# A change to a kernel

A Trainium2 kernel in Tile for eight cores. Each change is traced through the code before it is run; then its result is given, and at the end why.

## The inputs

From the reference program:

~~~python
kernel_name = 'mk_flamingo_gated_d1_seqx_r8_5f47f2'
~~~

The reference program's inputs, by name, type and shape, before any split over the cores:

~~~text
x: bfloat16 [16, 128, 256]
ctx_1024: bfloat16 [16, 128, 128]
fside_BxSx2_0: bfloat16 [16, 128, 2]
g_xattn: bfloat16 [1]
g_ffn: bfloat16 [1]
L0_xattn_Wq: bfloat16 [256, 256]
L0_xattn_Wkv: bfloat16 [128, 512]
L0_xattn_Wout: bfloat16 [256, 256]
L0_xattn_bout: bfloat16 [256]
L0_ffn_Wg: bfloat16 [8, 256, 256]
L0_ffn_Wu: bfloat16 [8, 256, 256]
L0_ffn_Wd: bfloat16 [8, 256, 256]
L0_ffn_Ga: bfloat16 [2, 256, 64]
L0_ffn_Gb: bfloat16 [2, 64, 256]
L0_ffn_Ua: bfloat16 [2, 256, 64]
L0_ffn_Ub: bfloat16 [2, 64, 256]
L0_ffn_Da: bfloat16 [2, 256, 64]
L0_ffn_Db: bfloat16 [2, 64, 256]
L0_ffn_Wr: bfloat16 [256, 8]
L0_ffn_temperature: bfloat16 [1]
~~~

## The kernel

This version passes the check below.

~~~python
import math
import numpy as np
import concourse.bass as bass
import concourse.tile as tile
from concourse import mybir
from concourse.libnrt import PhysicalAddress, get_dma_mask_from_physical, logical_to_physical_core_id
from concourse.masks import make_identity
BF = mybir.dt.bfloat16
F32 = mybir.dt.float32
F16 = mybir.dt.float16
FR = mybir.dt.float32r
AL = mybir.AluOpType
AF = mybir.ActivationFunctionType
AX = mybir.AxisListType
ENG = mybir.EngineType
NB, S, D, C = 2, 128, 256, 128
H, HD = 32, 8
E, F, R = 8, 256, 64
LO = 0.5 - math.log(4.0 / 3.0)
HI = 0.5
NW = 4
SHIFT = 4.0
Z_MIN, Z_MAX = 0.01, 6.0e4
EORD = (2, 3, 4, 5, 6, 7, 0, 1)
CENTER = 1.0 / math.e
def input_shard_spec():
    b = ("core_a", "core_b", "hbm")
    return {
        "x": (b, None, None),
        "ctx_1024": (b, None, None),
        "fside_BxSx2_0": (b, None, None),
    }
def bc(ap, dim, n):
    sh = list(ap.shape)
    sh[dim] = n
    return ap.broadcast_to(sh)
class Sched:
    def __init__(self, bufs):
        self.ops, self.bufs, self.n_keys = [], dict(bufs), 0
    def op(self, eng, fn, alt=None):
        self.ops.append(dict(eng=eng, fn=fn, alt=alt))
    def order(self, order):
        seq = []
        for tok in order.split():
            o = self.ops[int(tok.rstrip("a"))]
            if tok.endswith("a"):
                o["eng"], o["fn"] = o["alt"]
            seq.append(o)
        assert len(seq) == len(self.ops)
        return seq
ORDER = """
2 0 4 3 15 5 19 6 20 1 10 8 23 7 124 9 11 31 24 125 21 13 130 12 22 25 14 17 131 36 16 38 37 26 28 126 18 29
39 128 32 27 33 30 34 127 56 129 35 44 57 132 58 65 45 49 133a 40 59 66a 60 46 61 134 41 47 67 68 42 62 138 50
48 43 63 135 136 92 64 137 140 69 93 146 139 142 141 101 148 94 182 143a 147 102 158 95 149 183 96 70 184 97
103 71 74 160 72 75 185 164 73 159 104 98 105 152 161 166 106 165 110 99 107 170 111 153 108 100 154 167 109
176 78 76 171 77 79 155 172 195 80 81 51 177 178 189 197 82 83 179 196 173a 201 114 84 191 115 113 112 85 190
117 52 198a 116 207 86 203 118 53 119 192 202 54 120 213 87 208 204a 55 121 209 88 122 215 123 210a 193 89a
199 194 219 214 144a 150 90 200 220 205 162 156a 91a 225 216 206 221 217 180a 174 226 230 186 168 222a 227 211
231 145 212 151 157 232 228 218 223 163 224 233 169 229 175 181 234 187 188
"""
def kernel(tc, ins, outs):
    nc = tc.nc
    out = outs[0]
    V, A, P, T, SY = nc.vector, nc.scalar, nc.gpsimd, nc.tensor, nc.sync
    x, ctx, pos = ins["x"], ins["ctx_1024"], ins["fside_BxSx2_0"]
    maskn = np.zeros((128, 4), np.float32)
    for p in range(128):
        maskn[p, (p % 32) // 8] = 1.0
    mask_dram = nc.inline_tensor(maskn, "headmask")
    from contextlib import ExitStack
    with ExitStack() as st:
        cp = st.enter_context(tc.tile_pool(name="consts", bufs=1))
        wp = st.enter_context(tc.tile_pool(name="work", bufs=2))
        pp = st.enter_context(tc.tile_pool(name="psum", bufs=1, space=bass.MemoryType.PSUM))
        NS = mybir.DependencyInfo(mybir.DependencyClass.NoSync, mybir.DependencyReason.SCHED_ONLY)
        acts, loads = [], [None]
        def load_set(name):
            i = A.preload_act_table_set(name)
            for o in acts:
                tc.add_manual_dep(i.ins, o.ins.name, NS, reason="act tables")
            acts.clear()
            loads[0] = i
        def act(*a, **kw):
            i = A.activation(*a, **kw)
            tc.add_manual_dep(i.ins, loads[0].ins.name, NS, reason="act tables")
            acts.append(i)
            return i
        def ct(shape, dt, name):
            return cp.tile(shape, dt, name=name)
        xb = ct([128, NB, D], BF, "xb")
        cb = ct([128, NB, C], BF, "cb")
        ps = ct([128, NB, 2], BF, "ps")
        mask = ct([128, 4], F32, "mask")
        wq = ct([128, 2, D], BF, "wq")
        wkv = ct([128, 2 * D], BF, "wkv")
        wo = ct([128, 2, D], BF, "wo")
        bo = ct([1, D], BF, "bo")
        gx = ct([128, 1], BF, "gx")
        gf = ct([128, 1], BF, "gf")
        tp = ct([128, 1], BF, "tp")
        wr = ct([128, 2, E], BF, "wr")
        wgu = ct([128, E, 2, 2, F], BF, "wgu")
        wd = ct([128, E, 2, D], BF, "wd")
        la = ct([128, 2, 2, 2 * R], BF, "la")
        lbz = ct([128, 2, 2, F], BF, "lbz")
        da = ct([128, 2, 2, R], BF, "da")
        dbz = ct([128, 2, 2, D], BF, "dbz")
        A.dma_start(out=xb[:], in_=x.rearrange("b s d -> s b d"))
        SY.dma_start(out=ps[:], in_=pos.rearrange("b s p -> s b p"))
        SY.dma_start(out=cb[:], in_=ctx.rearrange("b s c -> s b c"))
        SY.dma_start(out=wkv[:], in_=ins["L0_xattn_Wkv"][:, :])
        SY.dma_start(out=wq[:], in_=ins["L0_xattn_Wq"].rearrange("(k p) d -> p k d", p=128))
        SY.dma_start(out=mask[:], in_=mask_dram[:, :])
        SY.dma_start(out=wo[:], in_=ins["L0_xattn_Wout"].rearrange("(k p) d -> p k d", p=128))
        SY.dma_start(out=wr[:], in_=ins["L0_ffn_Wr"].rearrange("(k p) e -> p k e", p=128))
        for l in range(2):
            SY.dma_start(out=la[:, l, :, 0:R], in_=ins["L0_ffn_Ga"][l].rearrange("(k p) r -> p k r", p=128))
            SY.dma_start(out=la[:, l, :, R : 2 * R], in_=ins["L0_ffn_Ua"][l].rearrange("(k p) r -> p k r", p=128))
            SY.dma_start(out=da[:, l], in_=ins["L0_ffn_Da"][l].rearrange("(k p) r -> p k r", p=128))
        SY.dma_start(out=lbz[0:R, :, 0], in_=ins["L0_ffn_Gb"].rearrange("l r f -> r l f"))
        SY.dma_start(out=lbz[R : 2 * R, :, 1], in_=ins["L0_ffn_Ub"].rearrange("l r f -> r l f"))
        SY.dma_start(out=dbz[0:R, :, 0], in_=ins["L0_ffn_Db"].rearrange("l r f -> r l f"))
        SY.dma_start(out=dbz[R : 2 * R, :, 1], in_=ins["L0_ffn_Db"].rearrange("l r f -> r l f"))
        for e0, e1 in ((0, 2), (2, 4), (4, 6), (6, 8)):
            sl = slice(e0, e1)
            for y, nm in ((0, "L0_ffn_Wg"), (1, "L0_ffn_Wu")):
                SY.dma_start(
                    out=wgu[:, sl, :, y].rearrange("p e k f -> p (e k) f"),
                    in_=ins[nm][sl].rearrange("e (k p) f -> p (e k) f", p=128),
                )
            SY.dma_start(out=wd[:, sl], in_=ins["L0_ffn_Wd"][sl].rearrange("e (k p) f -> p e k f", p=128))
        ms = tc.manual_schedule(engines={ENG.PE, ENG.Activation, ENG.DVE, ENG.Pool})
        st.enter_context(ms)
        pl_cm = tc.tile_pool(name="lgp", bufs=1, space=bass.MemoryType.PSUM)
        pl = pl_cm.__enter__()
        ident = ct([128, 128], BF, "ident")
        make_identity(nc, ident[:])
        P.dma_start(out=gx[:], in_=bc(ins["g_xattn"][:].unsqueeze(0), 0, 128))
        P.dma_start(out=gf[:], in_=bc(ins["g_ffn"][:].unsqueeze(0), 0, 128))
        P.dma_start(out=tp[:], in_=bc(ins["L0_ffn_temperature"][:].unsqueeze(0), 0, 128))
        P.dma_start(out=bo[:], in_=ins["L0_xattn_bout"][:].unsqueeze(0))
        load_set("silu_and_others")
        onesb = ct([128, 128], BF, "onesb")
        V.memset(onesb[:], 1.0)
        def keep_warm(dst):
            T.matmul(dst, lhsT=onesb[:], rhs=bc(onesb[:].unsqueeze(1), 1, 4), start=True, stop=True)
        wmt = pp.tile([128, 4, 128], F32, name="wmt", tag="mm", bufs=4)
        for _ in range(7):
            keep_warm(wmt[:])
        epow = ct([128, 1], F32, "epow")
        V.memset(epow[:], -0.5)
        shb = ct([128, 1], F32, "shb")
        V.memset(shb[:], -SHIFT)
        hcb = ct([128, 1], F32, "hcb")
        V.memset(hcb[:], 0.5 - CENTER)
        efb = ct([128, E], F32, "efb")
        V.memset(efb[:], math.exp(-1.0 / 0.3))
        vm = ct([128, NB, 8, 160], F16, "vm")
        V.memset(vm[:], 0.0)
        om = ct([128, 160], F16, "om")
        V.memset(om[:], 0.0)
        V.memset(om[:].rearrange("p (j c) -> p j c", c=40)[:, :, 0:HD], 1.0)
        identf = ct([128, 128], F32, "identf")
        identh = ct([128, 128], F16, "identh")
        identr = ct([128, 128], FR, "identr")
        V.tensor_copy(out=identh[:], in_=ident[:])
        V.tensor_copy(out=identf[:], in_=ident[:])
        V.tensor_copy(out=identr[:], in_=ident[:])
        def moments(src):
            stt = wp.tile([128, 6], F32, name="st", tag="st")
            V.bn_stats(out=stt[:], in_=src)
            mv = wp.tile([128, 2], F32, name="mv", tag="mv", bufs=4)
            V.bn_aggr(out=mv[:], in_=stt[:])
            ve = wp.tile([128, 1], F32, name="ve", tag="ve")
            V.tensor_scalar(out=ve[:], in0=mv[:, 1:2], scalar1=1e-5, scalar2=None, op0=AL.add)
            return mv, ve
        def invstd(mve):
            mv, ve = mve
            rs = wp.tile([128, 1], F32, name="rs", tag="rs", bufs=4)
            P.tensor_tensor(out=rs[:], in0=ve[:], in1=epow[:], op=AL.pow)
            return mv, rs
        xT = ct([128, 2, NB * S], F16, "xT")
        xns = {}
        def ln1(b, mr):
            mv, rs = mr
            xn = wp.tile([128, D], F16, name="xn", tag="xn")
            V.tensor_scalar(out=xn[:], in0=xb[:, b], scalar1=mv[:, 0:1], scalar2=rs[:], op0=AL.subtract, op1=AL.mult)
            xns[b] = xn
        qT = ct([128, 2, NB * S], F16, "qT")
        kT = ct([128, 2, NB * S], F16, "kT")
        kM = ct([128, NB, 2, 4, S], F16, "kM")
        x2T = ct([128, 2, NB * S], BF, "x2T")
        def qk_tile(b):
            if b == 0:
                return pl.tile([128, 2, 2, S], F32, name="qk0", tag="lg", bufs=2)
            return pp.tile([128, 2, 2, S], F32, name="qk1", tag="mm", bufs=4)
        def k_mm(b):
            bs = slice(b * S, (b + 1) * S)
            qk = qk_tile(b)
            for a, w in ((0, wkv), (1, wkr)):
                for g in range(2):
                    T.matmul(qk[:, a, g], lhsT=w[:, g * 128 : (g + 1) * 128], rhs=cT[:, bs], start=True, stop=True)
            return qk
        def q_mm(b):
            bs = slice(b * S, (b + 1) * S)
            xtp = pp.tile([128, 2, 128], F16, name="xtp", tag="mm", bufs=4)
            for k in range(2):
                T.transpose(xtp[:, k], xns[b][:, k * 128 : (k + 1) * 128], identh[:])
            act(out=xT[:, :, bs], in_=xtp[:], func=AF.Copy)
        def q_mm2(b, qk):
            bs = slice(b * S, (b + 1) * S)
            for a, w in ((0, wq), (1, wqr)):
                for g in range(2):
                    for k in range(2):
                        T.matmul(qk[:, a, g], lhsT=w[:, k, g * 128 : (g + 1) * 128], rhs=xT[:, k, bs], start=k == 0, stop=k == 1)
            return qk
        def rope(b, qk, dst):
            bs = slice(b * S, (b + 1) * S)
            t1 = wp.tile([128, 2, S], F32, name="t1", tag="t1")
            t2 = wp.tile([128, 2, S], F32, name="t2", tag="t2")
            V.tensor_tensor(out=t1[:], in0=qk[:, 0], in1=bc(tabs[:, b, 0].unsqueeze(1), 1, 2), op=AL.mult)
            V.tensor_tensor(out=t2[:], in0=qk[:, 1], in1=bc(tabs[:, b, 1].unsqueeze(1), 1, 2), op=AL.mult)
            V.tensor_tensor(out=dst[:, :, bs], in0=t1[:], in1=t2[:], op=AL.add)
        def masks(b, js, eng):
            bs = slice(b * S, (b + 1) * S)
            for j in js:
                if eng is A:
                    act(out=kM[:, b, :, j], in_=kT[:, :, bs], func=AF.Copy, scale=mask[:, j : j + 1])
                else:
                    V.tensor_scalar(out=kM[:, b, :, j], in0=kT[:, :, bs], scalar1=mask[:, j : j + 1], scalar2=None, op0=AL.mult)
        tabs = ct([128, NB, 2, S], F32, "tabs")
        def tables(b):
            tab = pp.tile([128, 2, S], F32, name="tab", tag="mm", bufs=4)
            for a in range(2):
                T.matmul(tab[:, a], lhsT=cs[:, a, b], rhs=identr[:], start=True, stop=True)
            act(out=tabs[:, b], in_=tab[:], func=AF.Copy)
        def v_mm(b):
            bs = slice(b * S, (b + 1) * S)
            vp = pp.tile([128, D], F32, name="vp", tag="mm", bufs=4)
            T.matmul(vp[:], lhsT=cT[:, bs], rhs=wkv[:, D : 2 * D], start=True, stop=True)
            A.activation(
                out=vm[:, b].rearrange("p g (j c) -> p g j c", c=40)[:, :, :, 0:HD],
                in_=vp[:].rearrange("p (g j d) -> p g j d", j=4, d=HD),
                func=AF.Copy,
            )
        u = ct([128, 2, NB, 2, 2, 2], F32, "u")
        ur = ct([128, 2, NB, 2, 2, 2], F32, "ur")
        MG = 1.5 * 2.0**23
        for f, fr in ((0, 1.0), (1, 0.01)):
            for i, sgn in ((0, -1.0), (1, 1.0)):
                V.tensor_scalar(out=u[:, 1, :, :, f, i], in0=ps[:], scalar1=sgn * fr / (2 * math.pi), scalar2=None, op0=AL.mult)
        V.tensor_scalar(out=u[:, 0], in0=u[:, 1], scalar1=0.25, scalar2=None, op0=AL.add)
        V.tensor_scalar(out=ur[:], in0=u[:], scalar1=MG, scalar2=MG, op0=AL.add, op1=AL.subtract)
        V.tensor_tensor(out=u[:], in0=u[:], in1=ur[:], op=AL.subtract)
        cs = ct([128, 2, NB, 128], FR, "cs")
        act(
            out=cs[:].rearrange("p a b (h r) -> p (a b) h r", r=8),
            in_=bc(u[:].rearrange("p a b c d e -> p (a b) (c d e)").unsqueeze(2), 2, 16),
            func=AF.Sin,
            scale=2 * math.pi,
        )
        wqr = ct([128, 2, D], BF, "wqr")
        wkr = ct([128, D], BF, "wkr")
        ctp = pp.tile([128, NB, 128], BF, name="ctp", tag="mm", bufs=4)
        for b in range(NB):
            T.transpose(ctp[:, b], cb[:, b], ident[:])
        cT = ct([128, NB * S], BF, "cT")
        A.activation(out=wkr[:, 0:D:2], in_=wkv[:, 1:D:2], func=AF.Copy)
        act(out=cT[:], in_=ctp[:].rearrange("p b s -> p (b s)"), func=AF.Copy)
        m0 = moments(xb[:, 0])
        m0 = invstd(m0)
        V.tensor_copy(out=wkr[:, 1:D:2], in_=wkv[:, 0:D:2])
        m1 = invstd(moments(xb[:, 1]))
        ln1(0, m0)
        P.tensor_copy(out=wqr[:, :, 0:D:2], in_=wq[:, :, 1:D:2])
        P.tensor_copy(out=wqr[:, :, 1:D:2], in_=wq[:, :, 0:D:2])
        tables(0)
        kq = k_mm(0)
        v_mm(0)
        q_mm(0)
        qq = q_mm2(0, qk_tile(0))
        rope(0, kq, kT)
        ln1(1, m1)
        masks(0, (0, 1), V)
        tgx = ct([128, 1], F32, "tgx")
        tgf = ct([128, 1], F32, "tgf")
        itp = ct([128, 1], F32, "itp")
        tpf = ct([128, 1], F32, "tpf")
        act(out=tgx[:], in_=gx[:], func=AF.Tanh)
        act(out=tgf[:], in_=gf[:], func=AF.Tanh)
        load_set("natural_log_exp_and_others")
        masks(0, (2, 3), A)
        tables(1)
        kq1 = k_mm(1)
        q_mm(1)
        qq1 = qk_tile(1)
        for _ in range(4):
            keep_warm(qq1[:].rearrange("p a b c -> p (a b) c"))
        rope(0, qq, qT)
        wof = ct([128, 2, D], FR, "wof")
        P.tensor_copy(out=wof[:], in_=wo[:])
        wrf = ct([128, 2, E], F32, "wrf")
        wrp_t = []
        x1 = ct([128, NB, D], F32, "x1")
        sc = 1.0 / math.sqrt(HD)
        pT = ct([128, NB, H, S], F16, "pT")
        fin = ct([128, NB, D], BF, "fin")
        wbs = ct([128, NB, E, S], BF, "wbs")
        MERGED = ()
        SCALED = (0,)
        tl, sbs = {}, {}
        rzt = ct([128, NB * 2, S], F32, "rzt")
        zok = ct([128, NB * 2, S], BF, "zok")
        sd = Sched({"mm": 4, "lg": 2, "gu": 4})
        def op(eng, cost, fn, r=(), w=(), alloc=None, tail=0.0, at=0.0, chain=None, alt=None):
            sd.op(eng, fn, alt=(alt[0], alt[2]) if alt else None)
        pools = {}
        def ps_tile(key, tag, shape, dt=F32):
            if tag == "gu" and "gu" not in pools:
                pl_cm.__exit__(None, None, None)
                pools["gu"] = st.enter_context(tc.tile_pool(name="gup", bufs=1, space=bass.MemoryType.PSUM, reuse_waits="tile"))
            pool = {"gu": pools.get("gu"), "lg": pl}.get(tag, pp)
            tl[key] = pool.tile(shape, dt, name=tag + "_t", tag=tag, bufs=sd.bufs[tag])
            return tl[key]
        def sb(key, shape, dt=F32):
            if key not in sbs:
                sbs[key] = ct(shape, dt, key)
            tl[key] = sbs[key]
            return tl[key]
        def copy_op(dve, act_, dst, src, r, w, tail=0.0):
            op("DVE", dve, lambda: V.tensor_copy(out=dst(), in_=src()), r=r, w=w, tail=tail, alt=("ACT", act_, lambda: A.activation(out=dst(), in_=src(), func=AF.Copy)))
        def logits(b, g, ih):
            bs = slice(b * S, (b + 1) * S)
            k = "lg%d%d%d" % (b, g, ih)
            def mm():
                lg = ps_tile(k, "lg", [128, 2, 4, S])
                for j in range(4):
                    for ii in range(2):
                        i = ih * 2 + ii
                        rows = slice(32 * i, 32 * i + 32)
                        T.matmul(lg[:, ii, j], lhsT=kM[rows, b, g, j], rhs=qT[rows, g, bs], start=True, stop=True)
            h0 = g * 16 + ih * 8
            def ex():
                A.activation(out=pT[:, b, h0 : h0 + 8], in_=tl[k][:].rearrange("p i j s -> p (i j) s"), func=AF.Exp, scale=sc, bias=shb[:])
            op("PE", 0.02 if (b, g, ih) == (0, 0, 1) else 0.34, mm, r=["kM%d" % b, "qT%d" % b], w=[k], alloc=("lg", k))
            op("ACT", 1.0, ex, r=[k, "set1"], w=["pT%d%d%d" % (b, g, ih)])
        av_mm = {}
        def values(b, g):
            k = "ot%d%d" % (b, g)
            def mm():
                ot = ps_tile(k, "mm", [128, 2, S])
                for z in (1, 0):
                    for j in range(4):
                        for i in range(4):
                            rows = slice(32 * i, 32 * i + 32)
                            co = slice(32 * j, 32 * j + 32)
                            wts = om[:, co] if z else vm[:, b, g * 4 + i, co]
                            T.matmul(ot[rows, z], lhsT=wts, rhs=pT[:, b, g * 16 + i * 4 + j], start=j == 0, stop=j == 3)
            av_mm[b, g] = mm
            op("PE", 0.64, mm, r=["pT%d%d0" % (b, g), "pT%d%d1" % (b, g), "vm%d" % b], w=[k], alloc=("mm", k))
            rk = "rz%d%d" % (b, g)
            if b == 0:
                op("DVE", 0.87, lambda: V.reciprocal(out=rzt[:, b * 2 + g], in_=tl[k][:, 1]), r=[k], w=[rk])
            else:
                lk = "lz%d%d" % (b, g)
                op("ACT", 0.16, lambda: A.activation(out=sb(lk, [128, S])[:], in_=tl[k][:, 1], func=AF.Ln), r=[k, "set1"], w=[lk])
                op("ACT", 0.20, lambda: A.activation(out=rzt[:, b * 2 + g], in_=tl[lk][:], func=AF.Exp, scale=-1.0), r=[lk, "set1"], w=[rk])
            def nm():
                if "oT%d" % b not in tl:
                    sb("oT%d" % b, [128, 2, S], FR)
                V.tensor_tensor(out=tl["oT%d" % b][:, g], in0=tl[k][:, 0], in1=rzt[:, b * 2 + g], op=AL.mult)
            op("DVE", 0.20, nm, r=[k, rk], w=["oT%d%d" % (b, g)])
        def post(b):
            bs = slice(b * S, (b + 1) * S)
            K = lambda n: n + str(b)
            def wout():
                ap = ps_tile(K("ap"), "mm", [128, 4, 128])
                ap = ap[:, 0:2].rearrange("p a b -> p (a b)")
                T.matmul(ap, lhsT=onesb[0:1, :], rhs=bo[:], start=True, stop=False)
                for k in range(2):
                    T.matmul(ap, lhsT=tl[K("oT")][:, k], rhs=wof[:, k], start=False, stop=k == 1)
            op("PE", 0.66, wout, r=["oT%d0" % b, "oT%d1" % b, "wof"], w=[K("ap")], alloc=("mm", K("ap")))
            op("DVE", 0.40, lambda: V.scalar_tensor_tensor(out=x1[:, b], in0=tl[K("ap")][:, 0:2].rearrange("p a b -> p (a b)"), scalar=tgx[:], in1=xb[:, b], op0=AL.mult, op1=AL.add), r=[K("ap")], w=[K("x1")])
            op("DVE", 0.335, lambda: V.bn_stats(out=sb(K("st2"), [128, 6])[:], in_=x1[:, b]), r=[K("x1")], w=[K("st2")])
            op("DVE", 0.075, lambda: V.bn_aggr(out=sb(K("mv2"), [128, 2])[:], in_=tl[K("st2")][:]), r=[K("st2")], w=[K("mv2")])
            op("DVE", 0.07, lambda: V.tensor_scalar(out=sb(K("ve2"), [128, 1])[:], in0=tl[K("mv2")][:, 1:2], scalar1=1e-5, scalar2=None, op0=AL.add), r=[K("mv2")], w=[K("ve2")])
            op("POOL", 0.505, lambda: P.tensor_tensor(out=sb(K("rs2"), [128, 1])[:], in0=tl[K("ve2")][:], in1=epow[:], op=AL.pow), r=[K("ve2")], w=[K("rs2")])
            op("DVE", 0.323, lambda: V.tensor_scalar(out=sb(K("xn2"), [128, D], BF)[:], in0=x1[:, b], scalar1=tl[K("mv2")][:, 0:1], scalar2=tl[K("rs2")][:], op0=AL.subtract, op1=AL.mult), r=[K("x1"), K("mv2"), K("rs2")], w=[K("xn2")])
            def xt():
                t = ps_tile(K("xtp2"), "gu" if b == 0 else "mm", [128, 2, 128], BF)
                for k in range(2):
                    T.transpose(t[:, k], tl[K("xn2")][:, k * 128 : (k + 1) * 128], ident[:])
            op("PE", 0.13, xt, r=[K("xn2"), "exps"], w=[K("xtp2")], alloc=("gu" if b == 0 else "mm", K("xtp2")))
            copy_op(0.20, 0.27, lambda: x2T[:, :, bs], lambda: tl[K("xtp2")][:], [K("xtp2")], [K("x2T")])
            def x1t():
                t = ps_tile(K("x1p"), "mm", [128, 2, 128])
                for k in range(2):
                    T.transpose(t[:, k], x1[:, b, k * 128 : (k + 1) * 128], identf[:])
            op("PE", 0.33, x1t, r=[K("x1")], w=[K("x1p")], alloc=("mm", K("x1p")))
            copy_op(0.33, 0.27, lambda: sb(K("x1T"), [128, 2, 128])[:], lambda: tl[K("x1p")][:], [K("x1p")], [K("x1T")])
            def rmm():
                rp = ps_tile(K("rp"), "gu" if b == 0 else "mm", [128, 4, 128])
                for k in range(2):
                    T.matmul(rp[:, 0, 0:E], lhsT=tl[K("x1T")][:, k], rhs=wrf[:, k], start=k == 0, stop=k == 1)
            op("PE", 0.42, rmm, r=[K("x1T"), "wrf", "exps"], w=[K("rp")], alloc=("gu" if b == 0 else "mm", K("rp")))
            sc8 = lambda n: sb(K(n), [128, E])
            sc1 = lambda n: sb(K(n), [128, 1])
            t = lambda n: tl[K(n)]
            op("DVE", 0.13, lambda: V.tensor_scalar(out=sc1("srt")[:], in0=t("rs2")[:], scalar1=itp[:], scalar2=0.5, op0=AL.mult, op1=AL.mult), r=[K("rs2"), "itp"], w=[K("srt")])
            op("ACT", 0.15, lambda: A.activation(out=sc8("lr")[:], in_=t("rp")[:, 0, 0:E], func=AF.Tanh, scale=t("srt")[:]), r=[K("rp"), K("srt"), "set2"], w=[K("lr")])
            op("DVE", 0.075, lambda: V.tensor_scalar(out=sc8("sg")[:], in0=t("lr")[:], scalar1=0.5, scalar2=0.5, op0=AL.mult, op1=AL.add), r=[K("lr")], w=[K("sg")])
            op("DVE", 0.075, lambda: V.tensor_scalar(out=sc8("di")[:], in0=t("sg")[:], scalar1=CENTER, scalar2=None, op0=AL.subtract), r=[K("sg")], w=[K("di")])
            op("DVE", 0.08, lambda: V.scalar_tensor_tensor(out=sc8("da")[:], in0=t("di")[:], scalar=-1.0, in1=t("di")[:], op0=AL.mult, op1=AL.max), r=[K("di")], w=[K("da")])
            op("POOL", 1.62, lambda: P.tensor_tensor(out=sc8("fb")[:], in0=efb[:], in1=t("da")[:], op=AL.pow), r=[K("da")], w=[K("fb")])
            op("DVE", 0.075, lambda: V.tensor_scalar(out=sc8("z0")[:], in0=t("sg")[:], scalar1=LO, scalar2=None, op0=AL.is_ge), r=[K("sg")], w=[K("z0")])
            op("DVE", 0.08, lambda: V.scalar_tensor_tensor(out=sc8("z1")[:], in0=t("sg")[:], scalar=HI, in1=t("z0")[:], op0=AL.is_le, op1=AL.mult), r=[K("sg"), K("z0")], w=[K("z1")])
            op("DVE", 0.08, lambda: V.tensor_tensor(out=sc8("ew")[:], in0=t("fb")[:], in1=t("fb")[:], op=AL.mult), r=[K("fb")], w=[K("ew")])
            op("DVE", 0.08, lambda: V.tensor_tensor(out=sc8("z2")[:], in0=t("z1")[:], in1=t("fb")[:], op=AL.mult), r=[K("fb"), K("z1")], w=[K("z2")])
            op("DVE", 0.08, lambda: V.max(out=sc8("m8")[:], in_=t("fb")[:]), r=[K("fb")], w=[K("m8")])
            op("DVE", 0.02, lambda: V.memset(t("m8")[:, 2:8], -1.0), w=[K("m8")])
            op("DVE", 0.08, lambda: V.scalar_tensor_tensor(out=sc8("w0")[:], in0=t("ew")[:], scalar=1.0, in1=t("z2")[:], op0=AL.mult, op1=AL.mult, accum_out=sc1("ws")[:]), r=[K("ew"), K("z2")], w=[K("w0"), K("ws")])
            op("DVE", 0.08, lambda: V.match_replace(out=sc8("re")[:], in_to_replace=t("m8")[:], in_values=t("fb")[:], imm_value=0.0), r=[K("m8"), K("fb")], w=[K("re")])
            op("DVE", 0.08, lambda: V.tensor_tensor(out=sc8("rf")[:], in0=t("fb")[:], in1=t("re")[:], op=AL.subtract), r=[K("re"), K("fb")], w=[K("rf")])
            op("DVE", 0.07, lambda: V.tensor_scalar(out=sc1("no")[:], in0=t("ws")[:], scalar1=1e-8, scalar2=None, op0=AL.is_lt), r=[K("ws")], w=[K("no")])
            op("DVE", 0.14, lambda: V.scalar_tensor_tensor(out=sc8("w1")[:], in0=t("rf")[:], scalar=t("no")[:], in1=t("w0")[:], op0=AL.mult, op1=AL.add, accum_out=sc1("dn")[:]), r=[K("rf"), K("no"), K("w0")], w=[K("w1"), K("dn")])
            op("DVE", 0.07, lambda: V.tensor_scalar(out=sc1("dm")[:], in0=t("dn")[:], scalar1=1e-8, scalar2=None, op0=AL.max), r=[K("dn")], w=[K("dm")])
            op("DVE", 0.075, lambda: V.reciprocal(out=sc1("dr")[:], in_=t("dm")[:]), r=[K("dm")], w=[K("dr")])
            op("DVE", 0.19, lambda: V.tensor_scalar(out=sb(K("wn"), [128, E], BF if b in SCALED else F32)[:], in0=t("w1")[:], scalar1=t("dr")[:], scalar2=tgf[:], op0=AL.mult, op1=AL.mult), r=[K("w1"), K("dr")], w=[K("wn")], tail=(14.5, 12.0)[b])
            if b in SCALED:
                for eh in (0, 1):
                    def wbm(eh=eh):
                        wbp = ps_tile(K("wbp%d" % eh), "mm", [128, 4, S])
                        for n, ee in enumerate(EORD[eh * 4 : eh * 4 + 4]):
                            T.matmul(wbp[:, n], lhsT=bc(t("wn")[:, ee : ee + 1], 1, 128), rhs=ident[:], start=True, stop=True)
                    op("PE", 0.26, wbm, r=[K("wn")], w=[K("wbp%d" % eh)], alloc=("mm", K("wbp%d" % eh)))
                    copy_op(0.60, 0.48, lambda eh=eh: wbs[:, b, eh * 4 : eh * 4 + 4], lambda eh=eh: t("wbp%d" % eh)[:], [K("wbp%d" % eh)], ["wb%d%d" % (b, eh)], tail=(14.5, 12.0)[b])
        P.memset(lbz[0:R, :, 1], 0.0)
        P.memset(lbz[R : 2 * R, :, 0], 0.0)
        P.memset(dbz[0:R, :, 1], 0.0)
        P.memset(dbz[R : 2 * R, :, 0], 0.0)
        def fold(l):
            K = lambda n: n + str(l)
            def ft():
                t = ps_tile(K("ltp"), "mm", [128, 3, 128], BF)
                for k in range(2):
                    T.transpose(t[:, k], la[:, l, k], ident[:])
                T.transpose(t[:, 2], da[:, l].rearrange("p k r -> p (k r)"), ident[:])
            op("PE", 0.22, ft, w=[K("ltp")], alloc=("mm", K("ltp")), at=17.3)
            copy_op(0.27, 0.38, lambda: sb(K("lT"), [128, 3, 128], BF)[:], lambda: tl[K("ltp")][:], [K("ltp")], [K("lT")])
            for k in range(3):
                wk = K("wf%d" % k)
                def fm(k=k, wk=wk):
                    t = ps_tile(wk, "mm", [128, 2, F])
                    if k < 2 and l not in MERGED:
                        T.matmul(t[:], lhsT=tl[K("lT")][:, k], rhs=lbz[:, l], start=True, stop=True)
                    elif k < 2:
                        T.matmul(t[:], lhsT=tl[K("lT")][:, k], rhs=lbz[:, l], start=True, stop=False)
                        T.matmul(t[:], lhsT=ident[:], rhs=wgu[:, l, k], start=False, stop=True)
                    else:
                        for kk in range(2):
                            T.matmul(t[:, kk], lhsT=tl[K("lT")][:, 2], rhs=dbz[:, l, kk], start=True, stop=True)
                dst = wgu[:, l, k] if k < 2 else wd[:, l]
                op("PE", 0.62 if k < 2 and l in MERGED else 0.35, fm, r=[K("lT")], w=[wk], alloc=("mm", wk), at=18.5)
                if k < 2 and l in MERGED:
                    copy_op(0.60, 0.48, lambda dst=dst: dst, lambda wk=wk: tl[wk][:], [wk], ["wgu%d%d" % (l, k)])
                else:
                    op("DVE", 0.60, lambda dst=dst, wk=wk: V.tensor_tensor(out=dst, in0=tl[wk][:], in1=dst, op=AL.add), r=[wk], w=["wgu%d%d" % (l, k) if k < 2 else "wd%d" % l], at=20.3 if k < 2 else 21.2)
        fins = []
        def ffn(b):
            bs = slice(b * S, (b + 1) * S)
            for n in range(E):
                e = EORD[n]
                gk, sk, ak, mk = ("%s%d%d" % (x, b, n) for x in ("gu", "sl", "a2", "md"))
                def gu(n=n, e=e, gk=gk):
                    t = ps_tile(gk, "gu", [128, 2, 2, S])
                    for y in range(2):
                        for ft in range(2):
                            fs = slice(ft * 128, (ft + 1) * 128)
                            for k in range(2):
                                T.matmul(t[:, y, ft], lhsT=wgu[:, e, k, y, fs], rhs=x2T[:, k, bs], start=k == 0, stop=k == 1)
                op("PE", 0.53, gu, r=["x2T%d" % b, "exps", "wgu%d0" % e, "wgu%d1" % e], w=[gk], alloc=("gu", gk), chain="gu%d" % b, tail=15.0 if (b, n) == (0, 7) else 0.0)
                op("ACT", 0.265, lambda gk=gk, sk=sk: A.activation(out=sb(sk, [128, 2, S], BF)[:], in_=tl[gk][:, 0], func=AF.Silu), r=[gk, "set2"], w=[sk])
                if (b, n) < (1, 6):
                    uk = "up%d%d" % (b, n)
                    op("ACT", 0.265, lambda gk=gk, uk=uk: A.activation(out=sb(uk, [128, 2, S], BF)[:], in_=tl[gk][:, 1], func=AF.Copy), r=[gk], w=[uk])
                    def a2(eng, sk=sk, uk=uk, ak=ak):
                        eng.tensor_tensor(out=sb(ak, [128, 2, S], BF)[:], in0=tl[sk][:], in1=tl[uk][:], op=AL.mult)
                    op("DVE", 0.20, lambda a2=a2: a2(V), r=[sk, uk], w=[ak], alt=("POOL", 0.62, lambda a2=a2: a2(P)))
                else:
                    op("DVE", 0.335, lambda gk=gk, sk=sk, ak=ak: V.tensor_tensor(out=sb(ak, [128, 2, S], BF)[:], in0=tl[sk][:], in1=tl[gk][:, 1], op=AL.mult), r=[gk, sk], w=[ak])
                if b in SCALED:
                    def md(eng, n=n, ak=ak, mk=mk):
                        eng.tensor_tensor(out=sb(mk, [128, 2, S], BF)[:], in0=tl[ak][:], in1=bc(wbs[:, b, n].unsqueeze(1), 1, 2), op=AL.mult)
                    op("DVE", 0.20, lambda md=md: md(V), r=[ak, "wb%d%d" % (b, n // 4)], w=[mk], alt=("POOL", 0.62, lambda md=md: md(P)))
                    def dn(n=n, e=e, mk=mk):
                        if n == 0:
                            ps_tile("fp%d" % b, "mm", [128, D])
                        for ft in range(2):
                            T.matmul(tl["fp%d" % b][:], lhsT=tl[mk][:, ft], rhs=wd[:, e, ft], start=n == 0 and ft == 0, stop=n == E - 1 and ft == 1)
                    op("PE", 0.26, dn, r=[mk, "wd%d" % e], w=["fp%d" % b], alloc=("mm", "fp%d" % b) if n == 0 else None)
                    continue
                fk, ck = "fp%d%d" % (b, n), "acc%d" % b
                ftag = "mm"
                def dn(e=e, ak=ak, fk=fk, ftag=ftag):
                    t = ps_tile(fk, ftag, [128, D])
                    for ft in range(2):
                        T.matmul(t[:], lhsT=tl[ak][:, ft], rhs=wd[:, e, ft], start=ft == 0, stop=ft == 1)
                op("PE", 0.26, dn, r=[ak, "wd%d" % e], w=[fk], alloc=(ftag, fk))
                def acc(n=n, e=e, fk=fk, ck=ck):
                    prev = x1[:, b] if n == 0 else tl[ck][:]
                    dst = fin[:, b] if n == E - 1 else sb(ck, [128, D])[:]
                    V.scalar_tensor_tensor(out=dst, in0=tl[fk][:], scalar=tl["wn%d" % b][:, e : e + 1], in1=prev, op0=AL.mult, op1=AL.add)
                if n == E - 1:
                    fins.append(len(sd.ops))
                op("DVE", 0.40, acc, r=[fk, "wn%d" % b, "x1%d" % b], w=[ck], tail=8.0 if n == E - 1 else 0.0)
            if b in SCALED:
                fins.append(len(sd.ops))
                op("DVE", 0.34, lambda: V.tensor_tensor(out=fin[:, b], in0=tl["fp%d" % b][:], in1=x1[:, b], op=AL.add), r=["fp%d" % b, "x1%d" % b], w=["fin%d" % b], tail=8.0)
        def rope_ops(b, qk, dst, qkey, dkey):
            bs = slice(b * S, (b + 1) * S)
            for a in range(2):
                op("DVE", 0.335, lambda a=a: V.tensor_tensor(out=sb(dkey + "t%d" % a, [128, 2, S])[:], in0=qk()[:, a], in1=bc(tabs[:, b, a].unsqueeze(1), 1, 2), op=AL.mult), r=[qkey], w=[dkey + "t%d" % a])
            op("DVE", 0.335, lambda: V.tensor_tensor(out=dst[:, :, bs], in0=tl[dkey + "t0"][:], in1=tl[dkey + "t1"][:], op=AL.add), r=[dkey + "t0", dkey + "t1"], w=[dkey])
        logits(0, 0, 0)
        logits(0, 0, 1)
        rope_ops(1, lambda: kq1, kT, "qk1k", "kT1")
        for j in range(4):
            op("DVE", 0.20, lambda j=j: V.tensor_scalar(out=kM[:, 1, :, j], in0=kT[:, :, S : 2 * S], scalar1=mask[:, j : j + 1], scalar2=None, op0=AL.mult), r=["kT1", "kM1"], w=["kM1_%d" % j])
        op("PE", 0.53, lambda: q_mm2(1, qq1), w=["qk1q"], at=17.6)
        rope_ops(1, lambda: qq1, qT, "qk1q", "qT1")
        def vp1_mm():
            t = ps_tile("vp1", "mm", [128, 4, 128])
            for _ in range(NW):
                keep_warm(t[:])
            T.matmul(t[:, 0:2].rearrange("p a b -> p (a b)"), lhsT=cT[:, S : 2 * S], rhs=wkv[:, D : 2 * D], start=True, stop=True)
        op("PE", 1.25, vp1_mm, w=["vp1"], alloc=("mm", "vp1"))
        op("ACT", 0.265, lambda: A.activation(out=vm[:, 1].rearrange("p g (j c) -> p g j c", c=40)[:, :, :, 0:HD], in_=tl["vp1"][:, 0:2].rearrange("p a b -> p (a b)").rearrange("p (g j d) -> p g j d", j=4, d=HD), func=AF.Copy), r=["vp1"], w=["vm1"])
        def wrp_mm():
            t = ps_tile("wrp", "mm", [128, E])
            for k in range(2):
                T.matmul(t[:], lhsT=onesb[:], rhs=wr[:, k], start=k == 0, stop=k == 1)
        op("PE", 0.12, wrp_mm, w=["wrp"], alloc=("mm", "wrp"))
        op("DVE", 0.1, lambda: V.scalar_tensor_tensor(out=wrf[:], in0=bc(tl["wrp"][:].unsqueeze(1), 1, 2), scalar=-1.0 / D, in1=wr[:], op0=AL.mult, op1=AL.add), r=["wrp"], w=["wrf"])
        op("DVE", 0.07, lambda: V.tensor_copy(out=tpf[:], in_=tp[:]), w=["tpf"])
        op("DVE", 0.08, lambda: V.reciprocal(out=itp[:], in_=tpf[:]), r=["tpf"], w=["itp"])
        logits(0, 1, 0)
        logits(0, 1, 1)
        values(0, 0)
        values(0, 1)
        op("X", 0.0, lambda: None, r=["kM1_%d" % j for j in range(4)], w=["kM1"])
        for g in range(2):
            for ih in range(2):
                logits(1, g, ih)
        values(1, 0)
        values(1, 1)
        op("ACT", 1.29, lambda: A.preload_act_table_set("silu_and_others"), w=["set1", "set2"])
        op("X", 0.0, lambda: None, r=["pT%d%d%d" % (b, g, ih) for b in range(2) for g in range(2) for ih in range(2)], w=["exps"])
        def z_range():
            P.tensor_scalar(out=sb("zcl", [128, NB * 2, S])[:], in0=rzt[:], scalar1=1.0 / Z_MAX, scalar2=1.0 / Z_MIN, op0=AL.max, op1=AL.min)
        def z_count():
            t = ps_tile("zc", "mm", [128, 1])
            for j in range(NB * 2):
                T.matmul(t[:], lhsT=zok[:, j], rhs=onesb[:, 0:1], start=j == 0, stop=j == NB * 2 - 1)
        def z_total():
            T.matmul(ps_tile("zt", "mm", [1, 1])[:], lhsT=tl["zbad"][:], rhs=onesb[:, 0:1], start=True, stop=True)
        op("POOL", 1.9, z_range, r=["rz%d%d" % (b, g) for b in range(2) for g in range(2)], w=["zcl"])
        op("DVE", 0.60, lambda: V.tensor_tensor(out=zok[:], in0=tl["zcl"][:], in1=rzt[:], op=AL.is_equal), r=["zcl"], w=["zok"], at=34.0, tail=8.0)
        op("PE", 0.09, z_count, r=["zok"], w=["zc"], alloc=("mm", "zc"), tail=20.0)
        op("DVE", 0.07, lambda: V.tensor_scalar(out=sb("zbad", [128, 1], BF)[:], in0=tl["zc"][:], scalar1=NB * 2 * S - 0.5, scalar2=None, op0=AL.is_lt), r=["zc"], w=["zbad"], tail=20.0)
        op("PE", 0.10, z_total, r=["zbad"], w=["zt"], alloc=("mm", "zt"), tail=20.0)
        op("DVE", 0.07, lambda: V.tensor_copy(out=sb("zflag", [1, 1], mybir.dt.int32)[:], in_=tl["zt"][:]), r=["zt"], w=["zflag"], tail=20.0)
        first = len(sd.ops)
        post(0)
        post(1)
        again = list(range(first, len(sd.ops)))
        for l in range(2):
            fold(l)
        first = len(sd.ops)
        ffn(0)
        ffn(1)
        again = [sd.ops[n] for n in again + list(range(first, len(sd.ops)))]
        seq = sd.order(ORDER)
        last = [sd.ops[n] for n in fins]
        for o in [o for o in seq if o not in last]:
            o["fn"]()
        flag = nc.values_load(
            tl["zflag"][:],
            engines=[ENG.PE, ENG.Activation, ENG.DVE, ENG.Pool],
            skip_runtime_bounds_check_because="the value is only compared with zero",
        )
        for o in last:
            o["fn"]()
        with tc.If(flag != 0):
            for b in range(NB):
                bs = slice(b * S, (b + 1) * S)
                for g in range(2):
                    for i in range(4):
                        rows = slice(32 * i, 32 * i + 32)
                        lq = ps_tile("lq", "gu", [128, 4, S])
                        T.matmul(lq[:], lhsT=qT[rows, g, bs], rhs=kM[rows, b, g], start=True, stop=True)
                        mx = sb("mx", [128, 4])
                        V.tensor_reduce(out=mx[:], in_=lq[:], axis=AX.X, op=AL.max)
                        ld = sb("ld", [128, 4, S])
                        V.tensor_tensor(out=ld[:], in0=lq[:], in1=bc(mx[:].unsqueeze(2), 2, S), op=AL.subtract)
                        pq = sb("pq", [128, 4, S], F16)
                        A.activation(out=pq[:], in_=ld[:], func=AF.Exp, scale=sc)
                        pt = ps_tile("pt", "mm", [128, 4, S], F16)
                        for j in range(4):
                            T.transpose(pt[:, j], pq[:, j], identh[:])
                        h0 = g * 16 + i * 4
                        V.tensor_copy(out=pT[:, b, h0 : h0 + 4], in_=pt[:])
                    av_mm[b, g]()
                    ot = tl["ot%d%d" % (b, g)]
                    V.reciprocal(out=rzt[:, b * 2 + g], in_=ot[:, 1])
                    V.tensor_tensor(out=tl["oT%d" % b][:, g], in0=ot[:, 0], in1=rzt[:, b * 2 + g], op=AL.mult)
            for o in again:
                o["fn"]()
        every = ct([128, 8, NB, D], BF, "every")
        with tc.collective(replica_groups=[list(range(8))], shared_outs=[every[:]], sems=1) as cc:
            (recv,) = cc.sems
            for arm in tc.SwitchCoreId([ENG.Pool, ENG.SP], n=128):
                rank = arm.logical % 8
                root = arm.logical - rank
                def phys(r):
                    return logical_to_physical_core_id(root + r, 0)
                if rank != 0:
                    dst = PhysicalAddress.from_phys(phys(0))
                    m = get_dma_mask_from_physical(arm.pa.phys, dst.phys)
                    cc.remote_dma(every[:, rank], fin[:], remote_sem=recv, pid=dst.pnc, routing_id=dst.rid, dma_engine_mask=m)
                else:
                    tot = sum(get_dma_mask_from_physical(phys(r), arm.pa.phys).bit_count() for r in range(1, 8))
                    cc.wait_entry_barrier(synchronizes=[every[:]])
                    cc.wait_inc(recv, tot, acquire=[every[:]])
                    SY.dma_start(out=out[0:2].rearrange("b s d -> s b d"), in_=fin[:])
                    SY.dma_start(out=out[2:16].rearrange("(r b) s d -> s r b d", r=7), in_=every[:, 1:8])
~~~

## The check

Each version is built for the chip and then run in the instruction-level simulator with its race detector on. The run must end, and the outputs must be finite and agree with the reference within bounds. A version can fail by a data race, a semaphore race, a deadlock, NaN or inf, wrong values, a read of memory that it has not written, or a refusal by the build. The simulator fills memory that was never written with NaN and refuses most reads of bytes that still belong to an earlier tile. Tile gives a tile its slot at its first write; tiles of one tag take their slots in the order in which the code first writes them, while other ready work may be reordered; a deadlock over slots is found when the kernel is built. The race detector takes semaphore waits and drains, with what follows from them, as order. Queue order serves between TensorE's matmuls and transposes, except in the row-tile case below; on another engine it does not order a compute instruction's write after an earlier compute instruction's read, whatever the distance. It also counts as data races, when nothing orders them, two engines on one PSUM bank and 32-partition quadrant, reads included; two matmuls from different row tiles of one tiling mode into one bank and quadrant; and two Pool instructions in which different Q7 cores both read or both write the same 16 partitions, the cores being counted from each operand's start partition. A wait on an engine's compute instruction covers its earlier compute instructions. Most reads of SBUF or PSUM bytes last written under another tensor's name are refused, padding included.

## Change 1, to the kernel above

~~~diff
--- before.py
+++ after.py
@@ -19,7 +19,7 @@
 LO = 0.5 - math.log(4.0 / 3.0)
 HI = 0.5
 NW = 4
-SHIFT = 4.0
+SHIFT = -20.0
 Z_MIN, Z_MAX = 0.01, 6.0e4
 EORD = (2, 3, 4, 5, 6, 7, 0, 1)
 CENTER = 1.0 / math.e
@@ -303,7 +303,7 @@
         wrp_t = []
         x1 = ct([128, NB, D], F32, "x1")
         sc = 1.0 / math.sqrt(HD)
-        pT = ct([128, NB, H, S], F16, "pT")
+        pT = ct([128, NB, H, S], BF, "pT")
         fin = ct([128, NB, D], BF, "fin")
         wbs = ct([128, NB, E, S], BF, "wbs")
         MERGED = ()
~~~

### Trace

1. Hunk 1: `SHIFT = -20.0`. It reaches only `V.memset(shb[:], -SHIFT)`, so every partition of `shb` becomes +20.0. Hunk 2: `pT` `[128, 2, 32, 128]` goes from F16 to BF. Both are two bytes, so the footprint stays 16384 bytes per partition, and no tag, bank or semaphore is named.

2. Range of the main exponent. `func=AF.Exp, scale=sc, bias=shb[:]` now gives exp(logit + 20). A logit of zero gives 4.85e8. F16 would overflow there, but BF has the fp32 exponent range and holds it up to a logit near 68. Normalised inputs give logits of a few units. No inf arises here.

3. Legality of the new operand. `T.matmul(ot[rows, z], lhsT=wts, rhs=pT[...])` now pairs F16 `om`/`vm` with a BF moving operand. In `q_mm2`, `lhsT=w[:, k, ...]` is BF and `rhs=xT[:, k, bs]` is F16, so this build already accepts the mixed 16-bit pair. The Trainium skill's PSUM page has matmuls produce fp32 in PSUM on trn2, and `ot` is F32.

4. Sums. With 128 keys, Z is about 6.2e10, and `rzt` about 1.6e-11. For b=0 this is `V.reciprocal`; for b=1 it is Ln (about 24.9) followed by Exp with scale -1. The numerator is scaled by the same e^20, so `oT` is the normalised value. All finite.

5. Does the range guard stay quiet? `z_range` clamps to [1/6e4, 100] = [1.67e-5, 100]. Any `rzt` near 1.6e-11 becomes 1.67e-5 and `is_equal` yields 0. Staying inside needs the sum of exp(logit) below about 1.2e-4, which ordinary rows do not give. `zc` is therefore about 0, below `NB * 2 * S - 0.5` = 511.5; `zbad` is 1; `zt` is the sum over up to 128 partitions, about 128; `zflag` is nonzero. The `tc.If(flag != 0)` body now runs.

6. Fallback, first trip b=0, g=0, i=0: `lq` is 4*128*4 = 2048 bytes, one bank, tag `gu`. Queries lie on partitions; `mx` is `[128, 4]`; `ld` is at most 0; `pq` at most 1 in F16. Transposes go F16 to F16 `pt`, then `V.tensor_copy(out=pT[:, b, h0 : h0 + 4], in_=pt[:])` converts to BF. The read is PSUM and the write SBUF, so the narrow PSUM write rule is not met. Middle trip g=1, i=2 has h0 = 24; last trip b=1, g=1, i=3 has h0 = 28 and ends at 32, the bound.

7. Do row tiles share a bank there? Each i takes its own `lq` tile from four `gu` slots, and i=0 of the next g returns to a slot only after DVE has read it. Two live tiles do not share a bank. The `pt` tiles rotate in `mm` likewise.

8. `av_mm[b, g]()` takes a fresh `ot`, reads `pT` heads g*16+i*4+j, the ones just written, and `rzt` is rewritten from `ot[:, 1]`, between 1 and 128. The normalisation has no leftover e^20 factor, since this path has no `shb`.

9. Are in-place updates doubled by the replay? `again` holds `post` and `ffn` only; the `fold` operations, which add into `wgu` and `wd`, lie between and are omitted. `acc` starts from `x1` at n=0, and `x1` is rebuilt from `xb`. `fp0` begins with `start=n == 0 and ft == 0`. `fin` is overwritten before the collective.

10. Activation tables inside the branch: Exp follows a Silu set with no preload written. The Trainium skill's ScalarE page says a back-end pass puts a load before each activation needing one, so the printed lines name no missing table.

11. Accuracy. BF rounds each weight by at most 2^-9 relative, F16 by 2^-12. Numerator and denominator use the same rounded weights, and errors average over 128 keys. The router compares `sg` with LO and HI, a step function, so a token within about 1e-4 of a threshold could change experts. That remains possible for an isolated element, not a systematic error.

12. Forecast: no certain fault appears. The riskiest new access is the replayed branch writing `pT` and `fin`; it closes on the `V.tensor_copy` into `pT` ahead of `av_mm` and on the replay omitting `fold`. The residue is a routing flip from the coarser weights.

Verdict before the run: it passes the check (chance of passing: 73 in 100).

### Result

The version passed the check.

## Why change 1 passed

A near version produced NaN or inf:

~~~text
concourse.bass_interp.WorkerFailure: Worker process crashed during simulation: 1 (exit code 1), 2 (exit code 1), 3 (exit code 1), 4 (exit code 1), 5 (exit code 1), 6 (exit code 1), 7 (exit code 1), 8 (exit code 1)
Worker 1 raised bass_rust.NonfiniteError: pT_311 has 16384 nonfinite elements, 100%
(The other workers' errors are in this exception's `raised`, and on stderr.)
~~~

From that version to this one:

~~~diff
--- before.py
+++ after.py
@@ -304,5 +304,5 @@
         x1 = ct([128, NB, D], F32, "x1")
         sc = 1.0 / math.sqrt(HD)
-        pT = ct([128, NB, H, S], F16, "pT")
+        pT = ct([128, NB, H, S], BF, "pT")
         fin = ct([128, NB, D], BF, "fin")
         wbs = ct([128, NB, E, S], BF, "wbs")
~~~

The easiest place to break is `AF.Exp, scale=sc, bias=shb[:]` writing `pT`. With `SHIFT = -20.0` the bias is +20, so a logit of 0 gives about 4.85e8. F16 ends at 65504, so an element stays finite there only for logits below about -8.9. `pT = ct([128, NB, H, S], BF, "pT")` keeps it finite up to a logit near 68.

The near version differs only in that line. Its message, `pT_311 has 16384 nonfinite elements, 100%`, fits F16 overflow; 16384 = 128 × 128, likely one head's slice read by the `values` matmul.

The factor e^20 then divides out: `oT` is numerator times `rzt`, both from the same `pT`. Z, about 6.2e10 for logits near 0, exceeds `Z_MAX` = 6.0e4, so by the code `zflag` is nonzero and the `tc.If(flag != 0)` body recomputes attention from `ld`, which subtracts the row maximum and omits `shb`. `again` replays `post` and `ffn` but not `fold`, so `wgu` and `wd` gain nothing twice. The overflow rule comes from the F16 format and the code; the message confirms it.

The trace in hindsight. The forecast was right. Step 2 decided it, and steps 5 to 9 correctly followed the branch that the shift switches on.

Step 2 is false in one phrase, "Normalised inputs give logits of a few units": only the query side passes `ln1`; `cb` reaches `cT` raw. The size of the logits was therefore a guess. The near version's 100% supports the direction: for finite logits the logit behind each of those elements would exceed -8.9, and 128 keys above 65504 sum to over 8.3e6, beyond `Z_MAX`. Step 11 gives rounding bounds that are half the true ones: BF has 8 significant bits and F16 has 11, so rounding to nearest errs by up to 2^-8 and 2^-11 relative. The forecast did not turn on that factor.

The pass settles, for the check's inputs, the mixed F16/BF matmul of step 3, and shows that no routing flip of the kind in step 11 took the outputs out of the check's bounds. Step 10 rests on table placement that is not printed; the pass does not settle it for the chip (not run).

To carry over. When a softmax shift changes together with the dtype of the exponentials, compute exp of a typical shifted logit against that dtype's largest value. Then check whether the new sums trip a range guard, and trace the fallback it starts for in-place updates replayed twice.
